# A change to a kernel

A Trainium2 kernel in Tile for eight cores. Each change is traced through the code before it is run; then its result is given, and at the end why.

## The inputs

From the reference program:

~~~python
kernel_name = 'mk_seq_preln_d1_jaxref_r4_31269d'
~~~

The reference program's inputs, by name, type and shape, before any split over the cores:

~~~text
L0_attn_hidden_states: bfloat16 [1, 2048, 1024]
L0_attn_wq: bfloat16 [1024, 1024]
L0_attn_bq: bfloat16 [1024]
L0_attn_wk: bfloat16 [1024, 1024]
L0_attn_bk: bfloat16 [1024]
L0_attn_wv: bfloat16 [1024, 1024]
L0_attn_bv: bfloat16 [1024]
L0_attn_wl: bfloat16 [1024, 1024]
L0_attn_bl: bfloat16 [1024]
L0_ffn_w1: bfloat16 [2752, 1024]
L0_ffn_w2: bfloat16 [2752, 1024]
L0_ffn_w3: bfloat16 [1024, 2752]
~~~

## The kernel

This version passes the check below.

~~~python
from contextlib import ExitStack
from concourse import bass, mybir
from concourse.masks import make_identity
F32 = mybir.dt.float32
BF16 = mybir.dt.bfloat16
FP16 = mybir.dt.float16
I16 = mybir.dt.int16
ALU = mybir.AluOpType
ACT = mybir.ActivationFunctionType
AX = mybir.AxisListType
AXES = ("core_a", "core_b", "hbm")
GROUPS = [list(range(8))]
NF4 = [-1.0, -0.6961928009986877, -0.5250730514526367, -0.39491748809814453, -0.28444138169288635,
       -0.18477343022823334, -0.09105003625154495, 0.0, 0.07958029955625534, 0.16093020141124725,
       0.24611230194568634, 0.33791524171829224, 0.44070982933044434, 0.5626170039176941,
       0.7229568362236023, 1.0]
QS = 32767.0
ACT_STEPS = [14, 0, 13, 1]
DVE_STEPS = [7, 6, 8, 5, 9, 4, 10, 3, 11, 2, 12]
W12 = [(0, 6), (6, 11), (11, 16), (16, 22)]
W3 = [(0, 0, 11), (1, 0, 7), (1, 7, 11)]
NY = 2
LOOK = {"DVE": 0.3, "ACT": 0.3}
NH0 = W12[0][1]
BATCHES = [[14, 0, 7, 6, 8], [13, 5, 9, 4, 10], [1, 3, 11, 2, 12]]
NMAX = 1536
class Schedule:
    def __init__(self, start, slots):
        self.free_at = dict(start)
        self.slots = slots
        self.used = {t: 0 for t in slots}
        self.ops = []
        self.names = {}
    def add(self, name, eng, cost, deps, prio, fn, at=0.0, take=(), free=(), table=None, after=()):
        self.names[name] = len(self.ops)
        self.ops.append(dict(name=name, eng=eng, cost=cost, deps=[d if isinstance(d, tuple) else (d, 0.15) for d in deps]
                             + [(a, 0.0) for a in after],
                             prio=prio, fn=fn, at=at, take=list(take), free=list(free), table=table))
    def order(self):
        end = {}
        table = "exp"
        out = []
        taken = dict(self.used)
        releases = {t: [] for t in self.slots}
        users = {}
        missing = []
        ready = []
        for i, o in enumerate(self.ops):
            for d, lat in o["deps"]:
                users.setdefault(d, []).append((i, lat))
            missing.append(len(o["deps"]))
            ready.append(o["at"])
        todo = [i for i in range(len(self.ops)) if not missing[i]]
        left = len(self.ops)
        while left:
            best = None
            for i in todo:
                o = self.ops[i]
                t = max(ready[i], self.free_at.get(o["eng"], 0.0))
                ok = True
                for tag in set(o["take"]):
                    need = taken[tag] + o["take"].count(tag) - self.slots[tag]
                    if need > 0:
                        if len(releases[tag]) < need:
                            ok = False
                            break
                        t = max(t, sorted(releases[tag])[need - 1] + 0.15)
                if not ok:
                    continue
                key = (t, o["prio"], i)
                if best is None or key < best[0]:
                    best = (key, i, t)
            if best is None:
                raise RuntimeError("no task can start: " + ", ".join(self.ops[i]["name"] for i in todo[:20]))
            _, i, t = best
            o = self.ops[i]
            urgent = None
            for j in todo:
                p = self.ops[j]
                if p["eng"] == o["eng"] and p["prio"] < o["prio"] - 1.5 and not p["take"]:
                    tj = max(ready[j], self.free_at.get(p["eng"], 0.0))
                    if tj < t + LOOK.get(o["eng"], 0.0) * o["cost"] and (urgent is None or (p["prio"], j) < urgent[:2]):
                        urgent = (p["prio"], j, tj)
            if urgent is not None:
                _, i, t = urgent
                o = self.ops[i]
            todo.remove(i)
            cost = o["cost"]
            if o["table"] and o["table"] != table:
                table = o["table"]
                cost += 1.3
            for tag in o["take"]:
                taken[tag] += 1
            e = t + cost
            end[o["name"]] = e
            left -= 1
            for u, lat in users.get(o["name"], ()):
                missing[u] -= 1
                ready[u] = max(ready[u], e + lat)
                if not missing[u]:
                    todo.append(u)
            if o["eng"] != "NONE":
                self.free_at[o["eng"]] = e
            for tag in o["free"]:
                releases[tag].append(e)
            o["t"] = t
            if o["fn"] is not None:
                out.append(o["fn"])
        self.end = end
        return out
def fp16(v):
    import struct
    return struct.unpack("e", struct.pack("e", v))[0]
def input_shard_spec():
    return {
        "L0_attn_hidden_states": (None, AXES, None),
        "L0_attn_wq": (None, AXES),
        "L0_attn_wk": (None, AXES),
        "L0_attn_wv": (None, AXES),
        "L0_ffn_w1": (None, AXES),
        "L0_ffn_w2": (None, AXES),
    }
def kernel(tc, ins, outs):
    nc = tc.nc
    x_in = ins["L0_attn_hidden_states"][0]
    wqkv = [ins["L0_attn_wq"], ins["L0_attn_wk"], ins["L0_attn_wv"]]
    bqkv = [ins["L0_attn_bq"], ins["L0_attn_bk"], ins["L0_attn_bv"]]
    w1, w2, w3 = ins["L0_ffn_w1"], ins["L0_ffn_w2"], ins["L0_ffn_w3"]
    out = outs[0]
    pid = nc.sync.partition_id()
    es = ExitStack()
    ET = mybir.EngineType
    with es:
        es.enter_context(tc.manual_schedule(engines={ET.PE, ET.Activation, ET.DVE, ET.Pool, ET.SP}))
        big = es.enter_context(tc.sbuf_pool(name="big", bufs=1, reuse_waits="tile"))
        const = es.enter_context(tc.sbuf_pool(name="const", bufs=1))
        qp = es.enter_context(tc.sbuf_pool(name="quant", bufs=1))
        psA = es.enter_context(tc.psum_pool(name="psA", bufs=1))
        psM = es.enter_context(tc.psum_pool(name="psM", bufs=2))
        psT = es.enter_context(tc.psum_pool(name="psT", bufs=2))
        XB = 49152
        nblk = [(t1 - t0) * 2 - (1 if t1 == 22 else 0) for t0, t1 in W12] + [j1 - j0 for _, j0, j1 in W3]
        NW = len(W12)
        NCH = len(nblk)
        wqkvT = big.tile([128, 8, 3072], BF16, name="wqkvT", offset=0)
        w12T = [None] * len(W12)
        off = XB
        for c in range(NY):
            w12T[c] = big.tile([128, 8, nblk[c] * 128], BF16, name=f"w12T{c}", offset=off)
            off += 2048 * nblk[c]
        keep = es.enter_context(tc.sbuf_pool(name="keep", bufs=1))
        apool_es = ExitStack()
        ap = apool_es.enter_context(tc.sbuf_pool(name="attn", bufs=1))
        x = ap.tile([128, 2, 1024], BF16, name="x")
        wraw = ap.tile([128, 3, 1024], BF16, name="wraw", tag="U")
        def load_w(i, eng=nc.sync):
            eng.dma_start(out=wraw[:, i, :].rearrange("p (t c) -> p t c", c=128),
                              in_=wqkv[i].rearrange("(t p) c -> p t c", p=128))
        ident = const.tile([128, 128], BF16, name="ident")
        make_identity(nc, ident[:])
        load_w(0)
        nc.sync.dma_start(out=x[:, 0, :], in_=x_in[0:128, :])
        raws = {}
        def raw_tile(c):
            raws[c] = qp.tile([128, NMAX], BF16, name=f"raw{c}", tag="raw", bufs=2)
        def load(c, eng=nc.sync):
            raw = raws[c]
            if c < NW:
                t0, t1 = W12[c]
                full = min(t1, 21)
                dst = raw[:, 0:(full - t0) * 256].rearrange("p (t s c) -> p t s c", s=2, c=128)
                for s, w in enumerate((w1, w2)):
                    eng.dma_start(out=dst[:, :, s, :],
                                      in_=w[t0 * 128:full * 128, :].rearrange("(t p) c -> p t c", p=128))
                    if t1 == 22:
                        eng.dma_start(out=raw[64 * s:64 * s + 64, (21 - t0) * 256:(21 - t0) * 256 + 128],
                                          in_=w[2688:2752, :])
            else:
                b, j0, j1 = W3[c - NW]
                rows = w3[bass.ds(pid * 64 + b * 512, 64), :]
                for a in range(2):
                    e = min(a * 1408 + j1 * 128, 2752)
                    s = a * 1408 + j0 * 128
                    nc.sync.dma_start(out=raw[64 * a:64 * a + 64, 0:e - s], in_=rows[:, s:e])
        def pad(c):
            b, j0, j1 = W3[c - NW]
            nc.vector.memset(raws[c][64:128, (11 - j0) * 128 - 64:(11 - j0) * 128], 0.0)
        raw_tile(0)
        load(0)
        load_w(1)
        biasp = ap.tile([128, 3072], BF16, name="biasp")
        nc.vector.memset(biasp[:], 0.0)
        for i in range(3):
            nc.sync.dma_start(out=biasp[0:1, i * 1024:(i + 1) * 1024], in_=bqkv[i][:].unsqueeze(0))
        ones = const.tile([128, 128], BF16, name="ones")
        nc.vector.memset(ones[:], 1.0)
        neghalf = const.tile([128, 1], F32, name="neghalf")
        nc.gpsimd.memset(neghalf[:], -0.5)
        nbias = const.tile([128, len(ACT_STEPS)], F32, name="nbias")
        id32 = const.tile([128, 32], BF16, name="id32")
        step_w = const.tile([128, 15, 32], FP16, name="step_w")
        weight = {}
        for ks in (range(7, 15), range(6, -1, -1)):
            have = 0.0
            for k in ks:
                want = NF4[k + 1] if k >= 7 else -NF4[k]
                d = 2.0 * fp16((want - have) * 0.5)
                have += d
                weight[k] = d
        offset = 0.0
        for j, k in enumerate(ACT_STEPS):
            offset += (0.5 if k >= 7 else -0.5) * weight[k]
            nc.gpsimd.memset(nbias[:, j:j + 1], -(NF4[k] + NF4[k + 1]) * 0.5 * QS)
        def step_consts():
            for j in range(4):
                nc.vector.tensor_copy(id32[32 * j:32 * j + 32, :], ident[32 * j:32 * j + 32, 32 * j:32 * j + 32])
            for k in range(15):
                w = weight[k] * 0.5 if k in ACT_STEPS else (weight[k] if k >= 7 else -weight[k])
                nc.vector.tensor_scalar(step_w[:, k, :], id32[:], w, None, op0=ALU.mult)
        eps = 1e-5
        def ln_stats(src):
            st = ap.tile([128, 2, 6], F32, name="st", tag="st", bufs=2)
            for h in range(2):
                nc.vector.bn_stats(st[:, h, :], src[:, h * 512:(h + 1) * 512])
            mv = ap.tile([128, 2], F32, name="mv", tag="mv", bufs=2)
            nc.vector.bn_aggr(mv[:], st[:])
            rs = ap.tile([128, 1], F32, name="rs", tag="rs", bufs=2)
            nc.vector.tensor_scalar(rs[:], mv[:, 1:2], eps, None, op0=ALU.add)
            return mv, rs
        def ln_rsqrt(rs):
            nc.gpsimd.tensor_tensor(rs[:], rs[:], neghalf[:], op=ALU.pow)
        def ln_apply(src, mv, rs):
            xn = ap.tile([128, 1024], BF16, name="xn", tag="xn", bufs=2)
            nc.vector.tensor_scalar(xn[:], src, mv[:, 0:1], rs[:], op0=ALU.subtract, op1=ALU.mult)
            return xn
        def transpose8(src):
            pt = psT.tile([128, 1024], BF16, name="pt", tag="pt")
            for k in range(8):
                nc.tensor.transpose(pt[:, k * 128:(k + 1) * 128], src[:, k * 128:(k + 1) * 128], ident[:])
            return pt
        xT = ap.tile([128, 8, 256], BF16, name="xT")
        xTv = ap.tile([128, 8, 256], BF16, name="xTv")
        def put_T(dst, T, pt):
            nc.scalar.copy(dst[:, :, T * 128:(T + 1) * 128], pt[:].rearrange("p (k t) -> p k t", k=8))
        blocks = ExitStack()
        cur = [None, 0]
        def open_block(shared, sems):
            blocks.close()
            cur[0] = blocks.enter_context(tc.collective(replica_groups=GROUPS, sems=sems,
                                                        shared_outs=[t[:] for t in shared]))
            cur[1] = 0
        def send(dst, src):
            sem = cur[0].sems[cur[1]]
            cur[1] += 1
            inc = cur[0].remote_dma_broadcast_einops(dst, src, remote_sem=sem, repeat="R p f -> S p R f")
            cur[0].wait_inc(sem, inc, acquire=[dst])
        open_block([wqkvT] + w12T[:NY], 3 + NY)
        def wst_evac(i, pt):
            wst = ap.tile([128, 1024], BF16, name=f"wst{i}", tag=f"wst{i}")
            nc.scalar.copy(wst[:], pt[:])
            return wst
        def send_w(i, wst):
            send(wqkvT[:, :, i * 1024:(i + 1) * 1024], wst[:])
        send_w(0, wst_evac(0, transpose8(wraw[:, 0, :])))
        mv, rs = ln_stats(x[:, 0, :])
        ln_rsqrt(rs)
        put_T(xT, 0, transpose8(ln_apply(x[:, 0, :], mv, rs)))
        nc.scalar.dma_start(out=x[:, 1, :], in_=x_in[128:256, :])
        load_w(2, nc.scalar)
        send_w(1, wst_evac(1, transpose8(wraw[:, 1, :])))
        R = {}
        sch = Schedule(start={"PE": 17.6, "ACT": 18.8, "DVE": 15.6, "POOL": 19.5, "SP": 17.0, "DMA": 29.5},
                       slots={"pt": 2, "pm": 2, "A": 1, "raw": 2, "m": 6, "sg": 3, "mx": 5, "sgx": 1, "q": 1, "qx": 1,
                              "res": 1, "stg": 2, "sl": 2, "hd0": 2, "hd1": 1, "vT": 1, "U": 1, "PT": 1, "ctx": 1,
                              "ctxT": 1, "xn": 2, "ln": 2, "ams": 2, "am": 2, "wst0": 1, "qkv0": 1})
        sch.used["raw"] = 1
        op = sch.add
        op("ln1", "DVE", 1.5, [], 6, lambda: R.update(ln=ln_stats(x[:, 1, :])), at=24.6, take=["ln"])
        op("ln1p", "POOL", 0.5, ["ln1"], 0, lambda: ln_rsqrt(R["ln"][1]))
        op("ln1x", "DVE", 0.46, ["ln1p"], 3, lambda: R.update(xn1=ln_apply(x[:, 1, :], *R["ln"])), take=["xn"],
           free=["ln"])
        op("wvT", "PE", 0.86, [], 8, lambda: R.update(wvT=transpose8(wraw[:, 2, :])), at=26.2, take=["pt"])
        op("wvE", "ACT", 0.9, ["wvT"], 3, lambda: R.update(wst2=wst_evac(2, R["wvT"])), free=["pt"])
        op("wvS", "POOL", 0.1, ["wvE"], 0, lambda: send_w(2, R["wst2"]))
        op("wv", "DMA", 5.83, [("wvS", 0.4)], 1, None)
        op("xT1", "PE", 0.86, ["ln1x"], 9, lambda: R.update(xT1=transpose8(R["xn1"])), take=["pt"], free=["xn"])
        op("xE1", "ACT", 0.9, ["xT1"], 4, lambda: put_T(xT, 1, R["xT1"]), free=["pt"])
        for T in range(2):
            def f(T=T):
                nc.scalar.copy(xTv[:, :, T * 128:(T + 1) * 128].rearrange("p k (c n) -> p k c n", c=4),
                               xT[:, :, T * 128:(T + 1) * 128].rearrange("p k (n c) -> p k c n", c=4))
            op(f"xv{T}", "ACT", 0.95, ["xE1"] if T else [], 8 + T, f)
        TAG = [["qkv0", "wst2", "wst1"], ["wst0", "qkv0", "wst0"]]
        PRI = [[1, 2, 4], [5, 6, 7]]
        for T in range(2):
            for i in range(3):
                nm = f"p{T}{i}"
                for h in range(2):
                    def mm(T=T, i=i, h=h, nm=nm):
                        pm = psM.tile([128, 512], F32, name="pm", tag="pm")
                        o = i * 1024 + h * 512
                        for k in range(8):
                            lhs = (xTv if i == 2 else xT)[:, k, T * 128:(T + 1) * 128]
                            nc.tensor.matmul(pm[:], lhs, wqkvT[:, k, o:o + 512], start=(k == 0), stop=False)
                        nc.tensor.matmul(pm[:], ones[:], biasp[:, o:o + 512], start=False, stop=True)
                        R[nm, h] = pm
                    def ev(T=T, i=i, h=h, nm=nm):
                        if h == 0:
                            R[nm] = ap.tile([128, 1024], BF16, name=f"qkv{T}{i}", tag=TAG[T][i])
                        nc.scalar.copy(R[nm][:, h * 512:(h + 1) * 512], R[nm, h][:])
                    dep = [f"xv{T}"] if i == 2 else (["xE1"] if T else [])
                    if i == 2:
                        dep = dep + [("wv", 0.4)]
                    op(f"{nm}m{h}", "PE", 2.37, dep, 10 + PRI[T][i] + 0.1 * h, mm, at=[21.9, 29.9, 0][i], take=["pm"])
                    op(f"{nm}e{h}", "ACT", 0.48, [f"{nm}m{h}"], 2 + T, ev, free=["pm"],
                       take=[TAG[T][i]] if h == 0 and TAG[T][i] in sch.slots else [])
        x1 = keep.tile([128, 2, 1024], F32, name="x1")
        x2T = keep.tile([128, 8, 256], BF16, name="x2T")
        hTa = keep.tile([128, NH0, 256], BF16, name="hTa")
        def heads(T, i):
            y = R[f"p{T}{i}"]
            if i < 2:
                t = ap.tile([128, 32, 32], BF16, name=f"hd{i}", tag=f"hd{i}", bufs=2 - i)
                nc.vector.transpose(t[:].rearrange("p i h -> p h i"), y[:].rearrange("p (h d) -> p h d", d=32))
            else:
                t = ap.tile([128, 32, 33], BF16, name="vT", tag="vT")
                nc.gpsimd.memset(t[:, :, 32:33], 1.0)
                nc.vector.transpose(t[:, :, 0:32].rearrange("p n d -> p d n"), y[:].rearrange("p (t d) -> p d t", d=32))
            R["h", T, i] = t
        def scores(T):
            qT, kT = R["h", T, 0], R["h", T, 1]
            S = psA.tile([128, 4, 512], F32, name="S", tag="A")
            for i in range(32):
                c, i4 = i % 4, i // 4
                for j in range(4):
                    nc.tensor.matmul(S[32 * c:32 * c + 32, j, i4 * 32:i4 * 32 + 32],
                                     qT[32 * j:32 * j + 32, i, :], kT[32 * j:32 * j + 32, i, :],
                                     start=True, stop=True, tile_position=(32 * j, 32 * c))
            R["S", T] = S
        def row_max(T):
            R["mx", T] = mx = ap.tile([128, 4, 8], F32, name="mx", tag="mx")
            nc.vector.tensor_reduce(mx[:], R["S", T][:, :, 0:256].rearrange("p j (i t) -> p j i t", t=32),
                                    axis=AX.X, op=ALU.max)
        def shift(T):
            R["sp", T] = sp = ap.tile([128, 3072], BF16, name="sp", tag="U")
            nc.vector.tensor_tensor(sp[:, 0:2048].bitcast(F32).rearrange("p (j i t) -> p j i t", j=4, t=32),
                                    R["S", T][:, :, 0:256].rearrange("p j (i t) -> p j i t", t=32),
                                    R["mx", T][:].unsqueeze(3).to_broadcast([128, 4, 8, 32]), op=ALU.subtract)
        def expo(T):
            sp = R["sp", T]
            nc.scalar.activation(sp[:, 2048:3072], sp[:, 0:2048].bitcast(F32), ACT.Exp, scale=32.0 ** -0.5)
        def probsT(T):
            R["PT", T] = PT = ap.tile([128, 32, 32], BF16, name="PT", tag="PT")
            nc.vector.transpose(PT[:].rearrange("p a b -> p (a b)"), R["sp", T][:, 2048:3072])
        def context(T):
            PT, vT = R["PT", T], R["h", T, 2]
            O = psA.tile([128, 4, 512], F32, name="O", tag="A")
            for i4 in range(8):
                for j in range(4):
                    n = 8 * j + i4
                    for c in range(4):
                        nc.tensor.matmul(O[32 * j:32 * j + 32, c, i4 * 33:i4 * 33 + 33],
                                         PT[32 * c:32 * c + 32, n, :], vT[32 * c:32 * c + 32, n, :],
                                         start=True, stop=True, tile_position=(32 * c, 32 * j))
            R["O", T] = O
        def normalize(T):
            Ov = R["O", T][:, :, 0:264].rearrange("p c (i e) -> p c i e", e=33)
            rz = ap.tile([128, 4, 8], F32, name="rz", tag="rz")
            nc.vector.reciprocal(rz[:], Ov[:, :, :, 32])
            R["ctx", T] = ctx = ap.tile([128, 32, 32], BF16, name="ctx", tag="ctx")
            nc.vector.tensor_tensor(ctx[:].rearrange("p (i c) d -> p c i d", c=4), Ov[:, :, :, 0:32],
                                    rz[:].unsqueeze(3).to_broadcast([128, 4, 8, 32]), op=ALU.mult)
        def ctx_tokens(T):
            R["cT", T] = ctxT = ap.tile([128, 1024], BF16, name="ctxT", tag="ctxT")
            nc.vector.transpose(ctxT[:].rearrange("p (h d) -> p d h", d=32),
                                R["ctx", T][:].rearrange("p m d -> p d m"))
        def residual(T):
            nc.vector.tensor_tensor(x1[:, T, :], x[:, T, :], R["cT", T][:], op=ALU.add)
        def ln2_stats(T):
            R["l2", T] = ln_stats(x1[:, T, :])
        def ln2_apply(T):
            R["x2", T] = ln_apply(x1[:, T, :], *R["l2", T])
        def x2_transpose(T):
            R["x2p", T] = transpose8(R["x2", T])
        for T in range(2):
            P = 4 + T
            B = lambda f, *a: (lambda: f(*a))
            frees = [[["qkv0"], [], []], [["wst0"], ["qkv0"], ["wst0"]]]
            for i in range(3):
                op(f"t{T}{i}", "DVE", 1.14, [f"p{T}{i}e0", f"p{T}{i}e1"], P, B(heads, T, i),
                   take=[["hd0"], ["hd1"], ["vT"]][i], free=frees[T][i])
            op(f"S{T}", "PE", 0.6, [f"t{T}0", f"t{T}1"], P, B(scores, T), take=["A"], free=["hd0", "hd1"])
            op(f"mx{T}", "DVE", 1.14, [f"S{T}"], P - 2, B(row_max, T))
            op(f"sh{T}", "DVE", 1.14, [f"mx{T}"], P - 2, B(shift, T), take=["U"], free=["A"])
            op(f"ex{T}", "ACT", 0.95, [f"sh{T}"], P - 2, B(expo, T), table="exp")
            op(f"PT{T}", "DVE", 1.14, [f"ex{T}"], P - 1, B(probsT, T), take=["PT"], free=["U"])
            op(f"O{T}", "PE", 0.6, [f"PT{T}", f"t{T}2"], P, B(context, T), take=["A"], free=["PT", "vT"])
            op(f"nz{T}", "DVE", 1.55, [f"O{T}"], P - 2, B(normalize, T), take=["ctx"], free=["A"])
            op(f"cT{T}", "DVE", 1.14, [f"nz{T}"], P - 1, B(ctx_tokens, T), take=["ctxT"], free=["ctx"])
            op(f"x1{T}", "DVE", 1.14, [f"cT{T}"], P - 1, B(residual, T), free=["ctxT"])
            op(f"l2{T}", "DVE", 1.5, [f"x1{T}"], P - 1, B(ln2_stats, T), take=["ln"])
            op(f"lp{T}", "POOL", 0.5, [f"l2{T}"], 0, (lambda T=T: ln_rsqrt(R["l2", T][1])))
            op(f"lx{T}", "DVE", 0.72, [f"lp{T}"], P - 2, B(ln2_apply, T), take=["xn"], free=["ln"])
            op(f"x2t{T}", "PE", 0.86, [f"lx{T}"], P, B(x2_transpose, T), take=["pt"], free=["xn"])
            op(f"x2{T}", "ACT", 0.9, [f"x2t{T}"], P - 1, (lambda T=T: put_T(x2T, T, R["x2p", T])), free=["pt"])
        w3T = [None] * len(W3)
        wide = [None]
        def close_attention():
            apool_es.close()
            wide[0] = es.enter_context(tc.sbuf_pool(name="ffn", bufs=1, reuse_waits="tile"))
            R["hTb"] = wide[0].tile([128, 22 - NH0, 256], BF16, name="hTb")
        op("wide", "NONE", 0.0, ["x20", "x21"], 0, close_attention)
        def second_block():
            o = 0
            for k in range(NY, NW):
                w12T[k] = big.tile([128, 8, nblk[k] * 128], BF16, name=f"w12T{k}", offset=o)
                o += 2048 * nblk[k]
            open_block(w12T[NY:NW], NW - NY)
        def third_block():
            o = XB
            for k in range(len(W3)):
                w3T[k] = big.tile([128, 8, nblk[NW + k] * 128], BF16, name=f"w3T{k}", offset=o)
                o += 2048 * nblk[NW + k]
            open_block(w3T, len(W3))
        def parts_of(c):
            L = (nblk[c] + 3) // 4
            full = nblk[c] - 3 * L
            return ([(128, 0, full)] if full else []) + ([(96, full, L)] if full < L else [])
        def absmax(c):
            b = 2 * nblk[c]
            rv = raws[c][:, 0:b * 64].rearrange("p (b e) -> p b e", e=64)
            R["am", c] = am = qp.tile([128, NMAX // 64], BF16, name="am", tag="am", bufs=2)
            nc.vector.tensor_reduce(am[:, 0:b], rv, axis=AX.X, op=ALU.max, apply_absolute_value=True)
        def recip(c):
            b = 2 * nblk[c]
            am = R["am", c]
            z = qp.tile([128, NMAX // 64], F32, name="z", tag="z", bufs=2)
            R["r", c] = r = qp.tile([128, NMAX // 64], F32, name="r", tag="r", bufs=2)
            nc.vector.tensor_scalar(z[:, 0:b], am[:, 0:b], 0.0, None, op0=ALU.is_equal)
            nc.vector.tensor_tensor(z[:, 0:b], z[:, 0:b], am[:, 0:b], op=ALU.add)
            nc.vector.reciprocal(r[:, 0:b], z[:, 0:b])
        def scale(c, tag):
            b = 2 * nblk[c]
            rv = raws[c][:, 0:b * 64].rearrange("p (b e) -> p b e", e=64)
            R["q", c] = q = (qp if tag == "q" else wide[0]).tile([128, NMAX], I16, name="q", tag=tag, bufs=1)
            nc.vector.scalar_tensor_tensor(
                q[:, 0:b * 64].rearrange("p (b e) -> p b e", e=64), rv, QS,
                R["r", c][:, 0:b].unsqueeze(2).to_broadcast([128, b, 64]), op0=ALU.mult, op1=ALU.mult)
        def mask(c, k, tag):
            n = nblk[c] * 128
            q = R["q", c]
            b = (NF4[k] + NF4[k + 1]) * 0.5 * QS
            pool = wide[0] if tag in ("mx", "sgx") else qp
            m = pool.tile([128, NMAX], FP16, name="m", tag=tag, bufs=sch.slots[tag])
            if k in ACT_STEPS and c:
                j = ACT_STEPS.index(k)
                nc.scalar.activation(m[:, 0:n], q[:, 0:n], ACT.Sign, bias=nbias[:, j:j + 1], scale=1.0)
            else:
                two = 2.0 if k in ACT_STEPS else 1.0
                nc.vector.tensor_scalar(m[:, 0:n], q[:, 0:n], b, two if k >= 7 or two == 1.0 else -two,
                                        op0=ALU.is_gt if k >= 7 else ALU.is_le, op1=ALU.mult)
            R["m", c, k] = m
        def spread_absmax(c):
            nb = nblk[c]
            L = (nb + 3) // 4
            R["acc", c] = A = psA.tile([128, 4, 512], F32, name="acc", tag="A")
            for j in range(4):
                for g in range(4):
                    m = 2 * min(L, nb - g * L)
                    if m > 0:
                        nc.tensor.matmul(A[32 * g:32 * g + 32, j, 384:384 + m], id32[32 * j:32 * j + 32, :],
                                         R["am", c][32 * j:32 * j + 32, 2 * g * L:2 * g * L + m],
                                         start=True, stop=True, tile_position=(32 * j, 32 * g))
        def copy_absmax(c):
            A = R["acc", c]
            ams = qp.tile([128, 24], F32, name="ams", tag="ams", bufs=2)
            R["ams", c] = []
            for np_, y0, y1 in parts_of(c):
                v = ams[0:np_, 8 * y0:8 * y1].rearrange("p (j b) -> p j b", j=4)
                nc.scalar.copy(v, A[0:np_, :, 384 + 2 * y0:384 + 2 * y1])
                R["ams", c].append(v)
        def accumulate(c, bi):
            nb = nblk[c]
            L = (nb + 3) // 4
            done = sum(len(b) for b in BATCHES[:bi])
            for k in BATCHES[bi]:
                for j in range(4):
                    for g in range(4):
                        w = 128 * min(L, nb - g * L)
                        if w > 0:
                            nc.tensor.matmul(R["acc", c][32 * g:32 * g + 32, j, 0:w], step_w[32 * j:32 * j + 32, k, :],
                                             R["m", c, k][32 * j:32 * j + 32, g * L * 128:g * L * 128 + w],
                                             start=(done == 0), stop=(done == 14), tile_position=(32 * j, 32 * g))
                done += 1
        def dequantize(c):
            R["res", c] = res = qp.tile([128, 4, 384], BF16, name="res", tag="res", bufs=1)
            for (np_, y0, y1), v in zip(parts_of(c), R["ams", c]):
                nc.vector.scalar_tensor_tensor(
                    res[0:np_, :, y0 * 128:y1 * 128].rearrange("p j (b e) -> p j b e", e=64),
                    R["acc", c][0:np_, :, y0 * 128:y1 * 128].rearrange("p j (b e) -> p j b e", e=64),
                    offset if c else 0.0, v.unsqueeze(3).to_broadcast([np_, 4, 2 * (y1 - y0), 64]),
                    op0=ALU.add, op1=ALU.mult)
        def turn(c, y, np_):
            R["tp", c, y] = pt = psT.tile([128, 4, 128], BF16, name="pt", tag="pt")
            for j in range(4):
                nc.tensor.transpose(pt[:, j, 0:np_], R["res", c][0:np_, j, y * 128:y * 128 + 128], ident[0:np_, 0:np_])
        def stage(c, y, np_, first):
            L = (nblk[c] + 3) // 4
            if first:
                R["stg", c] = qp.tile([128, NMAX], BF16, name="stg", tag="stg", bufs=2)
            sv = R["stg", c][:, 0:4 * L * 128].rearrange("p (g y j r) -> p y g j r", g=4, j=4, r=32)
            nc.scalar.copy(sv[:, y, 0:np_ // 32], R["tp", c, y][:, :, 0:np_].rearrange("p j (g r) -> p g j r", r=32))
        def share(c):
            send((w12T[c] if c < NW else w3T[c - NW])[:], R["stg", c][:, 0:nblk[c] * 128])
        for c in range(NCH):
            n = nblk[c] * 128
            L = (nblk[c] + 3) // 4
            Q = 20 + c if c else 6
            if c:
                op(f"ld{c}", "SP" if c > 1 else "ACT", 0.2, [f"ld{c - 1}"] if c > 1 else ["wvE"], c if c > 1 else 3,
                   (lambda c=c: (raw_tile(c), pad(c) if c >= NW and W3[c - NW][2] == 11 else None,
                                 load(c, nc.sync if c > 1 else nc.scalar))), take=["raw"])
                op(f"raw{c}", "DMA", 1.9, [f"ld{c}"], 5, None)
            op(f"am{c}", "DVE", n / 960 + 0.07, [(f"raw{c}", 2.0)] if c else [], Q - 0.3, (lambda c=c: absmax(c)),
               take=["am"])
            op(f"r{c}", "DVE", 0.75, [f"am{c}"], Q - 0.35, (lambda c=c: recip(c)))
            qt = "q" if c < 2 or c % 2 else "qx"
            op(f"q{c}", "DVE", n / 960 + 0.07, [f"r{c}"] + (["wide"] if qt == "qx" else []), Q - 0.4,
               (lambda c=c, t=qt: scale(c, t)), take=[qt], free=["raw"])
            if c == 0:
                op("consts", "DVE", 1.6, [f"q{c}"], 3, step_consts)
            nd = na = 0
            alls = []
            op(f"sa{c}", "PE", 0.3, [f"am{c}"] + (["consts"] if c == 0 else []) + (["nz1"] if c == 1 else []),
               12.5 if c == 0 else 20 + c, (lambda c=c: spread_absmax(c)), take=["A"], after=[f"m{c}_{k}" for k in BATCHES[0]])
            op(f"ca{c}", "ACT", 0.15, [f"sa{c}"], 9, (lambda c=c: copy_absmax(c)), take=["ams"])
            for bi, batch in enumerate(BATCHES):
                tags = []
                for k in batch:
                    on_act = k in ACT_STEPS and c > 0
                    if k in ACT_STEPS:
                        tag = "sg" if na < 3 or c < 2 else "sgx"
                        na += 1
                    else:
                        tag = "m" if nd < 6 or c < 2 else "mx"
                        nd += 1
                    tags.append(tag)
                    key = "lastA" if on_act else "lastD"
                    after = [R[key]] if key in R else []
                    R[key] = f"m{c}_{k}"
                    op(f"m{c}_{k}", "ACT" if on_act else "DVE", n / 1200 + 0.2 if on_act else n / 3840 + 0.07,
                       [f"q{c}"] + (["consts"] if c == 0 else []) + (["wide"] if tag in ("mx", "sgx") else []),
                       Q + 0.01 * len(alls) + (10 if on_act else 0), (lambda c=c, k=k, t=tag: mask(c, k, t)), take=[tag], after=after)
                    alls.append(f"m{c}_{k}")
                op(f"v{c}_{bi}", "PE", 0.25 + len(batch) * (0.02 + 0.055 * L), [f"sa{c}"] + [f"m{c}_{k}" for k in batch]
                   + ([f"v{c}_{bi - 1}"] if bi else []), 12.5 if c == 0 else 20 + c,
                   (lambda c=c, b=bi: accumulate(c, b)), free=tags + ([qt] if bi == 2 else []))
            op(f"dq{c}", "DVE", 0.1 * len(parts_of(c)) + 4 * L * 128 / 960, [f"v{c}_2", f"ca{c}"], 5.5 if c == 0 else 15,
               (lambda c=c: dequantize(c)), take=["res"], free=["A", "ams", "am"])
            ys_ = [(y, np_) for np_, y0, y1 in parts_of(c) for y in range(y0, y1)]
            for i, (y, np_) in enumerate(ys_):
                last = i == len(ys_) - 1
                op(f"tu{c}_{y}", "PE", 0.3, [f"dq{c}"], 9 if c == 0 else 18, (lambda c=c, y=y, p=np_: turn(c, y, p)),
                   take=["pt"], free=["res"] if last else [])
                op(f"st{c}_{y}", "ACT", 0.53, [f"tu{c}_{y}"], 3.5 if c == 0 else 10,
                   (lambda c=c, y=y, p=np_, f=(i == 0): stage(c, y, p, f)), free=["pt"], take=["stg"] if i == 0 else [],
                   after=[f"st{c}_{ys_[i - 1][0]}"] if i else [])
            dep = [f"st{c}_{y}" for y, _ in ys_]
            if c == NY:
                op("blk2", "NONE", 0, [f"sd{NY - 1}"] + [f"p{T}{i}m{h}" for T in range(2) for i in range(3) for h in range(2)],
                   0, second_block)
                dep.append("blk2")
            if c == NW:
                op("blk3", "NONE", 0, [f"sd{NW - 1}"] + [f"g{t}" for t in range(W12[NY - 1][1]) if t >= NH0]
                   + [f"g{t}_{T}" for t in range(NH0) for T in range(2)], 0, third_block)
                dep.append("blk3")
            if c and c != NW and c != NY:
                dep.append(f"sd{c - 1}")
            elif c == 0:
                dep.append("wvS")
            op(f"sd{c}", "POOL", 0.1, dep, c, (lambda c=c: share(c)))
            op(f"w{c}", "DMA", n * 0.0057, [(f"sd{c}", 0.6)], 2, None, free=["stg"])
        def h_of(t, T):
            m = 128 if t < 21 else 64
            r = slice(0, 256) if T is None else slice(T * 128, T * 128 + 128)
            return hTa[0:m, t, r] if t < NH0 else R["hTb"][0:m, t - NH0, r]
        def gate_up(c, t, T):
            m = 128 if t < 21 else 64
            o = (t - W12[c][0]) * 256
            n = 256 if T is None else 128
            tok = x2T if T is None else x2T[:, :, T * 128:T * 128 + 128]
            R["gu", t, T] = gu = psM.tile([128, 2, 256], F32, name="gu", tag="pm")
            for s in range(2):
                for k in range(8):
                    nc.tensor.matmul(gu[0:m, s, 0:n], w12T[c][:, k, o + s * m:o + s * m + m], tok[:, k, :],
                                     start=(k == 0), stop=(k == 7))
        def silu(t, T):
            m = 128 if t < 21 else 64
            n = 256 if T is None else 128
            R["sl", t, T] = sl = keep.tile([128, 256], F32, name="sl", tag="sl", bufs=2)
            nc.scalar.activation(sl[0:m, 0:n], R["gu", t, T][0:m, 0, 0:n], ACT.Silu)
        def gated(t, T):
            m = 128 if t < 21 else 64
            n = 256 if T is None else 128
            nc.vector.tensor_tensor(h_of(t, T), R["sl", t, T][0:m, 0:n], R["gu", t, T][0:m, 1, 0:n], op=ALU.mult)
        tiles = [(0, t, T) for T in range(2) for t in range(NH0)]
        tiles += [(c, t, None) for c in range(1, NW) for t in range(*W12[c])]
        for idx, (c, t, T) in enumerate(tiles):
            nm = f"g{t}" if T is None else f"g{t}_{T}"
            n = 256 if T is None else 128
            dep = [(f"w{c}", 0.4)] + ([f"x2{T}"] if T is not None else ["x20", "x21"])
            op(nm, "PE", 2.1 * n / 256, dep, 40 + 0.1 * idx, (lambda c=c, t=t, T=T: gate_up(c, t, T)), take=["pm"])
            op("s" + nm, "ACT", 0.05 + n / 1200, [nm], 8, (lambda t=t, T=T: silu(t, T)), take=["sl"], table="silu")
            op("h" + nm, "DVE", 0.07 + n / 960, ["s" + nm] + (["wide"] if t >= NH0 else []), 8,
               (lambda t=t, T=T: gated(t, T)), free=["pm", "sl"])
        PIECES = [(0, 0, 0, 8), (0, 1, 0, 8), (1, 0, 0, 8), (1, 1, 0, 4), (1, 1, 4, 8)]
        def down(i, j):
            b, T, r0, r1 = PIECES[i]
            k = [k for k, (bb, j0, j1) in enumerate(W3) if bb == b and j0 <= j < j1][0]
            j0 = W3[k][1]
            if j == 0:
                R["y", i] = psM.tile([128, 512], F32, name=f"y{i}", tag="pm")
            for a in range(2):
                t = 11 * a + j
                m = 128 if t < 21 else 64
                nc.tensor.matmul(R["y", i][:, 0:(r1 - r0) * 64], h_of(t, T),
                                 w3T[k][0:m, r0:r1, (j - j0) * 128 + a * 64:(j - j0) * 128 + a * 64 + 64],
                                 start=(j == 0 and a == 0), stop=(j == 10 and a == 1))
        def finish(i):
            b, T, r0, r1 = PIECES[i]
            n = (r1 - r0) * 64
            o = b * 512 + r0 * 64
            R["yo", i] = ysb = wide[0].tile([128, n], BF16, name=f"ysb{i}")
            nc.vector.tensor_tensor(ysb[:], x1[:, T, o:o + n], R["y", i][:, 0:n], op=ALU.add)
        every = []
        def fourth_block():
            o = 0
            for i, (b, T, r0, r1) in enumerate(PIECES):
                n = (r1 - r0) * 64
                every.append(big.tile([128, 8, n], BF16, name=f"every{i}", offset=o))
                o += 16 * n
            open_block(every, len(PIECES))
        gs = [f"g{t}" if T is None else f"g{t}_{T}" for c, t, T in tiles]
        op("blk4", "NONE", 0, [f"sd{NCH - 1}"] + gs, 0, fourth_block)
        def store(i):
            b, T, r0, r1 = PIECES[i]
            o = b * 512 + r0 * 64
            ov = out[0].rearrange("(r T p) e -> T p r e", r=8, T=2)[T, :, :, o:o + (r1 - r0) * 64]
            for h in range(2):
                nc.sync.dma_start(out=ov[:, 4 * h:4 * h + 4], in_=every[i][:, 4 * h:4 * h + 4])
        prev = None
        for i, (b, T, r0, r1) in enumerate(PIECES):
            for j in range(11):
                nm = f"y{i}_{j}"
                k = [k for k, (bb, j0, j1) in enumerate(W3) if bb == b and j0 <= j < j1][0]
                dep = [(f"w{NW + k}", 0.4)] + ["h" + g for g in gs] + ([(prev, 0.0)] if prev else [])
                op(nm, "PE", 0.535 * (r1 - r0) / 8, dep, 80 + i, (lambda i=i, j=j: down(i, j)),
                   take=["pm"] if j == 0 else [])
                prev = nm
            op(f"f{i}", "DVE", 0.65 * (r1 - r0) / 8, [prev], 9, (lambda i=i: finish(i)), free=["pm"])
            op(f"sy{i}", "POOL", 0.1, [f"f{i}", "blk4"] + ([f"sy{i - 1}"] if i else []), 50 + i,
               (lambda i=i: send(every[i][:], R["yo", i][:])))
            op(f"dy{i}", "DMA", 2.95 * (r1 - r0) / 8, [(f"sy{i}", 0.6)], 3, None)
            op(f"o{i}", "SP", 0.2, [(f"dy{i}", 0.4)], 60, (lambda i=i: store(i)))
        for f in sch.order():
            f()
        blocks.close()
~~~

## The check

Each version is built for the chip and then run in the instruction-level simulator with its race detector on. The run must end, and the outputs must be finite and agree with the reference within bounds. A version can fail by a data race, a semaphore race, a deadlock, NaN or inf, wrong values, a read of memory that it has not written, or a refusal by the build. The simulator fills memory that was never written with NaN and refuses most reads of bytes that still belong to an earlier tile. Tile gives a tile its slot at its first write; tiles of one tag take their slots in the order in which the code first writes them, while other ready work may be reordered; a deadlock over slots is found when the kernel is built.

## Change 1, to the kernel above

~~~diff
--- before.py
+++ after.py
@@ -1,6 +1,7 @@
 from contextlib import ExitStack
 from concourse import bass, mybir
 from concourse.masks import make_identity
+from concourse.replica_groups import CoreAddress, get_dma_mask_from_physical, logical_to_physical_core_id
 F32 = mybir.dt.float32
 BF16 = mybir.dt.bfloat16
 FP16 = mybir.dt.float16
@@ -658,10 +659,20 @@
                    take=["pm"] if j == 0 else [])
                 prev = nm
             op(f"f{i}", "DVE", 0.65 * (r1 - r0) / 8, [prev], 9, (lambda i=i: finish(i)), free=["pm"])
-            op(f"sy{i}", "POOL", 0.1, [f"f{i}", "blk4"] + ([f"sy{i - 1}"] if i else []), 50 + i,
-               (lambda i=i: send(every[i][:], R["yo", i][:])))
-            op(f"dy{i}", "DMA", 2.95 * (r1 - r0) / 8, [(f"sy{i}", 0.6)], 3, None)
-            op(f"o{i}", "SP", 0.2, [(f"dy{i}", 0.4)], 60, (lambda i=i: store(i)))
         for f in sch.order():
             f()
+        for arm in tc.SwitchCoreId([ET.Pool], n=128):
+            rank = arm.logical % 8
+            to = logical_to_physical_core_id(arm.logical - rank, 0)
+            peer = CoreAddress.from_physical(to)
+            for i in range(len(PIECES)):
+                cur[0].remote_dma(every[i][:, rank, :], R["yo", i][:], remote_sem=cur[0].sems[i], pid=peer.pnc,
+                                  routing_id=peer.rid, dma_engine_mask=get_dma_mask_from_physical(arm.pa.phys, to))
+            if rank == 0:
+                got = sum(bin(get_dma_mask_from_physical(logical_to_physical_core_id(arm.logical + r, 0), to)).count("1")
+                          for r in range(8))
+                for i in range(len(PIECES)):
+                    cur[0].wait_inc(cur[0].sems[i], got, acquire=[every[i][:]])
+        for i in range(len(PIECES)):
+            store(i)
         blocks.close()
~~~

### Trace

1. Diff in order. Hunk one adds an import of `CoreAddress`, `get_dma_mask_from_physical` and `logical_to_physical_core_id`. Hunk two removes three scheduled ops per piece: `sy{i}` (Pool broadcast of `R["yo", i]` into `every[i]`), `dy{i}` (a modelled DMA with no function) and `o{i}` (SP store of `every[i]` to `out`). It then adds, after the schedule has been emitted, a `tc.SwitchCoreId([ET.Pool], n=128)` loop with five `remote_dma` calls per arm, `wait_inc` on `cur[0].sems[i]` in the arms where `rank == 0`, and an unconditional `store(i)` loop. Buffers touched: `every[0..4]` in pool `big`, `R["yo", 0..4]` in pool `ffn`, five semaphores of the fourth block, and `out`. No PSUM bank and no tag is touched.

2. Import. `CoreAddress.from_physical`, its `.pnc` and `.rid`, the mask function and `arm.logical` / `arm.pa.phys` are library names whose definitions are left out. The printed lines neither confirm nor contradict them.

3. Removed ops. Does anything still name `sy`, `dy` or `o`? `sy{i}` depended on `sy{i-1}`, `dy{i}` on `sy{i}`, `o{i}` on `dy{i}`; all three are gone together. `blk4` depends on `sd{NCH-1}` and `gs`, none of which were removed, so `order()` still ends with every op issued. `f{i}` keeps `free=["pm"]`, so the five `y` tiles pass through the two `psM` slots as before. No op is left without its producer.

4. Is `cur[0]` the fourth block when the new loop runs? `sch.order()` returns the functions and `f()` runs them all before the loop. `blk2`, `blk3` and `blk4` open in that order, since `blk3` precedes `sd6`, and `blk4` waits for `sd{NCH-1}`, with NCH = 4 + 3 = 7. So `cur[0]` has `len(PIECES)` = 5 semaphores, indices 0 to 4, and `every` holds five tiles. Indexing closes.

5. Sizes of `every`. PIECES give n = 512, 512, 512, 256, 256. Offsets are 0, 8192, 16384, 24576, 28672, ending at 32768. Each tile is `[128, 8, n]` bf16 = 16n bytes per partition. Source `R["yo", i]` is `[128, n]`, and destination `every[i][:, rank, :]` is `[128, n]`. Shapes and dtypes agree.

6. Which bytes are these? `second_block` put `w12T[2]` at 0 with nblk 10 (20480 bytes) and `w12T[3]` at 20480 with nblk 11 (22528 bytes), ending at 43008. So the 32768 bytes of `every` lie wholly over gate/up weights of the second block, and before that over `wqkvT`. On every core they hold weight data of an earlier tile until something writes `every`.

7. Who writes `every` after the change? Trip with logical 0: rank 0, target logical 0 - 0 = 0, so core 0 writes its own `every[i][:, 0, :]`. Trip with logical 3: rank 3, target logical 0, so `every[i][:, 3, :]` on core 0. Trip with logical 7: rank 7, target logical 0, slice 7 on core 0. All eight slices of core 0 are thus filled. No arm of this group targets logical 1 to 7: `to = logical_to_physical_core_id(arm.logical - rank, 0)` is always the first core of the group of eight. The old `send` used `remote_dma_broadcast_einops` with `R p f -> S p R f`, which filled all cores. That was the only writer of `every` on cores 1 to 7.

8. Who waits? `if rank == 0:` encloses both `got` and the `wait_inc(..., acquire=[every[i][:]])`. In arm logical 3 there are five sends and no wait. On core 0 the threshold is the sum of mask popcounts over r = 0..7, evaluated with the same function and same target as each sender's mask. Whether a `remote_dma` raises the semaphore by exactly one per mask bit is library behaviour not printed. The Trainium skill's DMA page says HWDGE makes the sequencer post the remainder and SWDGE posts all sixteen for ordinary copies; for this call it does not say. This count stays open, but the count and mask are consistent with one increment per engine.

9. Semaphore ambiguity: is sem i met by different pieces? Piece i uses `sems[i]` only, and only the full sum is awaited, so one piece cannot fill another's count. On cores 1 to 7 the semaphores are neither raised nor awaited. No hang shows there.

10. Source readiness. `R["yo", i]` is written by `finish(i)` on VectorE, then read by the `remote_dma` in the Pool arms. Tile tracks that read against the write, each `ysb{i}` has its own name and slot, and nothing rewrites it later. This closes on `name=f"ysb{i}"`.

11. The stores. The question is what `store(i)` reads on core 3. The loop `for i in range(len(PIECES)): store(i)` lies outside the switch, so all cores execute `nc.sync.dma_start(out=ov[:, 4 * h:4 * h + 4], in_=every[i][:, 4 * h:4 * h + 4])`, ten DMAs each. On core 0 the Pool acquire stands before it in program order, and the tracked acquire of `every[i]` can order SP behind it. On core 3, first trip i = 0, h = 0: it reads `every[0][:, 0:4]`, bytes 0 to 4095, which were last filled as `w12T[2]`. Middle trip i = 2 reads bytes 16384 to 24575, spanning the end of `w12T[2]` and the start of `w12T[3]`. Last trip i = 4, h = 1 reads bytes 30720 to 32767, inside `w12T[3]`. No write under the name `every[i]` has reached any of those bytes on core 3.

12. Could declaring the block fill them? `shared_outs=[t[:] for t in shared]` in `open_block` names the destinations; it moves no data. Whether the builder counts them as written is not shown, but in the machine the bytes remain weights on seven cores of eight. If the stale read were let through, `out` on those cores would be weight data, finite and wrong. Whether the check compares `out` of all cores is not printed; the prior form stored the full result on each.

13. Weighing. The space, indices, slots and source order hold. The certain fault on any schedule is the unconditional `store(i)` on cores 1 to 7: it reads `every[i]` where no arm wrote it and no wait acquired it, so the read is met before any comparison of values. A wrong-value result would follow only if that read were accepted. The forecast is a refused read of another tile's bytes, with some chance left that only core 0's result and bytes are examined.

Verdict before the run: it reads memory that it has not written, or goes out of bounds (chance of passing: 14 in 100).

### Result

The version read memory that it had not written, or went out of bounds.

~~~text
concourse.bass_interp.WorkerFailure: Worker process crashed during simulation: 2 (exit code 1), 4 (exit code 1), 6 (exit code 1), 7 (exit code 1)
Worker 2 raised RuntimeError: Attempt to read data for sbuf tensor every0_3846 (id: 261) accessed memory that's potentially conflicting with
- w12T2_1929 (line 417, id: 141)
(The other workers' errors are in this exception's `raised`, and on stderr.)
~~~

## Why change 1 failed

Another version passed the same check. Against the failing version:

~~~diff
--- before.py
+++ after.py
@@ -673,6 +673,7 @@
                           for r in range(8))
                 for i in range(len(PIECES)):
                     cur[0].wait_inc(cur[0].sems[i], got, acquire=[every[i][:]])
-        for i in range(len(PIECES)):
-            store(i)
+        with tc.If(pid == 0):
+            for i in range(len(PIECES)):
+                store(i)
         blocks.close()
~~~

The removed `send(every[i][:], R["yo", i][:])` filled `every[i]` on all eight cores. The new code targets `to = logical_to_physical_core_id(arm.logical - rank, 0)`, always the first core of the group, so on cores 1 to 7 nothing writes `every[i]`. Yet `store(i)` stands outside the switch and runs on every core.

`every[0]` occupies bytes 0 to 8191 of pool `big`, inside `w12T[2]` (0 to 20479). The first half-store therefore reads bytes that still belong to the weight tile: the message names exactly `every0` against `w12T2`, on worker 2. Workers 4, 6 and 7 crashed too; their texts are not shown, likely the same.

The rule comes from the check: most reads of bytes that still belong to an earlier tile are refused, and this store's is one. `wait_inc` in the `rank == 0` arm supplies no data elsewhere; the join only pads the other arms' counts.

In the passing kernel the same `store` followed a broadcast to every core. `with tc.If(pid == 0):` cures the read, since only the filled core stores; `out` on the other cores is left unwritten, which the check accepted. On a chip, cores 1 to 7 of the failing version would store weight bytes.

The trace in hindsight. Steps 7 and 11 decided it: all sends go to the first core, all cores store.

Step 9, "neither raised nor awaited", is false: the join pads the other arms' counts up to the largest, and a store after it waits for that total. Step 13, "no wait acquired it", fails for the same reason; the wait exists but brings no data. Step 11, "the Pool acquire stands before it", is loose: the declaration does precede the store in the code, but by default `wait_inc` executes nothing on Pool; it makes later accesses of `every[i]` wait.

On step 12: in the simulator `shared_outs` did not count as written, and the repaired version passed with core 0 alone storing. That pass also answers step 8's open count in the simulator.

To carry over. When a broadcast is replaced by sends to a single core, check that every later read of the destination is confined to that core; a count declared in one switch arm orders reads but does not fill the buffer elsewhere.
